# A change to a kernel

A Trainium2 kernel in raw Bass for eight cores. Each change is traced through the code before it is run; then its result is given, and at the end why.

## The inputs

From the reference program:

~~~python
kernel_name = 'mk_seq_preln_d2_jaxref_1024_c0d6e6'
~~~

The reference program's inputs, by name, type and shape, before any split over the cores:

~~~text
L0_attn_x: float32 [16, 2048, 1024]
L0_attn_W_dq: float32 [1024, 256]
L0_attn_W_uq: float32 [256, 1024]
L0_attn_W_dkv: float32 [1024, 256]
L0_attn_W_uk: float32 [256, 1024]
L0_attn_W_uv: float32 [256, 1024]
L0_attn_W_o: float32 [1024, 1024]
L0_ffn_gate_w: float32 [1024, 8]
L0_ffn_gate_b: float32 [8]
L0_ffn_expert_w: float32 [8, 1024, 1024]
L0_ffn_expert_b: float32 [8, 1024]
L1_attn_ln_gamma: float32 [1024]
L1_attn_ln_beta: float32 [1024]
L1_attn_W_qkv: float32 [3072, 1024]
L1_attn_b_qkv: float32 [3072]
L1_attn_W_out: float32 [1024, 1024]
L1_attn_b_out: float32 [1024]
L1_ffn_Wq: float32 [1024, 1024]
L1_ffn_Wk: float32 [1024, 1024]
L1_ffn_Wv: float32 [1024, 1024]
L1_ffn_Wo: float32 [1024, 1024]
L1_ffn_Ws1: float32 [1024, 256]
L1_ffn_bs1: float32 [256]
L1_ffn_Ws2: float32 [256, 1]
L1_ffn_bs2: float32 [1]
~~~

## The kernel

This version passes the check below. Parts that the changes do not touch are left out, as marked.

~~~python
import math
import numpy as np
import concourse.bass as bass
import concourse.mybir as mybir
from concourse.bass_utils import run_bass_kernel_spmd
F32 = mybir.dt.float32
BF16 = mybir.dt.bfloat16
AF = mybir.ActivationFunctionType
ALU = mybir.AluOpType
AX = mybir.AxisListType
S = 2048
DM = 1024
# ... lines 13 to 15 left out
NE = 8
GS = 16
NT = S // 128
EPS = 1e-5
# ... lines 20 to 63 left out
    for hp in range(8):
# ... lines 65 to 95 left out
P0, P1, P2, P3, P4, P5, P6, P_END = (0, 16384, 32768, 40960, 53248, 59392,
                                     63488, 67584)
WOUT_SPLIT = 6
LAG = 1
SUM_LAG = 3
class Ev:
    def __init__(self, sem, n, by=1, off=0):
        self.sem, self.n, self.by, self.off = sem, n, by, off
    def upto(self, seq, i):
        return (seq * self.n + self.off + i + 1) * self.by
class Eng:
# ... lines 107 to 110 left out
        self.order = nc.alloc_semaphore(name + "_order")
        self.n = 0
    def wait_ge(self, ev, seq, i):
        self._at_least(ev.sem, ev.upto(seq, i))
    def after(self, n):
        self._at_least(self.order, n)
# ... lines 117 to 123 left out
    def go(self, ins):
        if self.held is not None:
            ins._wait_ge(*self.held)
            self.held = None
        return ins
    def own(self, ins):
        self.go(ins).then_inc(self.order)
        self.n += 1
        return self.n
    def dma(self, dst, src, ev):
        if self.held is not None:
            self.e.wait_ge(*self.held)
            self.held = None
        self.e.dma_start(dst, src).then_inc(ev.sem, 16)
class Plan:
    def __init__(self, causal, mm_k, mm_v, run):
        self.slots = []
        for hp in range(8):
# ... lines 142 to 153 left out
        for i in full:
            kt = self.slots[i][2]
            if kt % run:
                self.adds[i] = len(self.adds)
            if kt % run == run - 1:
                self.sums_at[i + SUM_LAG].append((self.n_runs, i))
                for j in range(run):
# ... lines 161 to 169 stand in the diff
        def proj(hp):
            k = [(("k", hp, q), j, mm_k, 1.0)
# ... lines 172 to 174 left out
            if hp == 0:
                pair, t0, t1 = 0, 0, 16
            elif hp % 2 == 1:
                pair, t0, t1 = hp // 2 + 1, 0, 8 if hp < 7 else 0
            else:
                pair, t0, t1 = hp // 2, 8, 16
            v = [(("v", pair, t), j, 2 * mm_v, 0.5)
                 for t in range(t0, t1, 2) for j in range(2 * mm_v)]
            nk = [(("nk", hp, 0), j, 4, 0.25) for j in range(4)]
            nq = [(("nq", hp, 0), j, 4, 0.25) for j in range(4)]
            nb = [(("nb", hp, 0), j, 2, 1.0 - 0.75 * j) for j in range(2)]
            h = len(v) // 2
            return k + q[:2 * mm_k] + nk + q[2 * mm_k:] + v[:h] + nq + v[h:] + nb
        def take(units, into, i):
            u = units.pop(0)
            g, j, m, cost = u
# ... lines 191 to 222 stand in the diff
        self.n_groups = len(self.order)
class Core:
    def __init__(self, nc, n_seq):
# ... lines 226 to 233 left out
        self.bn = a("bn", [128, 4 * 12], F32).ap()
        self.mv = a("mv", [128, NT * 2], F32).ap()
        self.lnv = a("lnv", [128, NT * 2], F32).ap()
        self.rs = a("rs", [128, NT * 2], F32).ap()
        self.hs = a("hs", [128, NT * 2], F32).ap()
        self.cst = a("cst", [128, 8], F32).ap()
# ... lines 240 to 253 left out
        self.psb = self.ps.bitcast(BF16)
# ... lines 255 to 265 left out
        self.x_d = nc.dram_tensor("x", [n_seq, S, DM], F32,
                                  kind="ExternalInput").ap()
        self.out_d = nc.dram_tensor("out", [n_seq, S, DM], F32,
                                    kind="ExternalOutput").ap()
        self.plan = (Plan(True, 2, 2, 2), Plan(False, 8, 8, 4))
        self.rows_d = nc.dram_tensor("row_sums", [2, 2, 512], F32).ap()
        self.events()
    def ev(self, name, n, by=1):
        return Ev(self.nc.alloc_semaphore(name), n, by)
    def two(self, name, n0, n1, by=1):
        sem = self.nc.alloc_semaphore(name)
        return Ev(sem, n0 + n1, by), Ev(sem, n0 + n1, by, n0)
    def events(self):
        ev, two = self.ev, self.two
        d = lambda name, n=1: ev("dma_" + name, n, 16)
        self.d_auxf, self.d_auxb = d("auxf"), d("auxb")
        self.d_vl1, self.d_gwf, self.d_gb = d("vl1"), d("gwf"), d("gb")
        self.d_blo = d("blo")
# ... lines 284 to 290 stand in the diff
        self.d_w1o = d("w1o")
# ... lines 292 to 297 left out
        p0, p1 = self.plan
        self.t_sc = two("scores", p0.n, p1.n)
        self.t_ex = two("exps", p0.n, p1.n)
        self.t_cx = two("contexts", p0.n, p1.n)
# ... lines 302 to 309 left out
        self.t_cn = two("ctx_scaled", 32, 32)
        self.t_fl = two("fill", p0.n_groups, p1.n_groups)
        self.t_fe = two("fill_out", p0.n_groups, p1.n_groups)
        self.t_sq = two("squares", 64, 64)
        self.t_m8 = two("norm_cols", 16, 16)
        self.t_gv = two("guard_sq", 8, 8)
# ... lines 316 to 322 stand in the diff
        self.c_be = ev("c_be", 1)
        self.c_g, self.c_gf = ev("c_gate", 16), ev("c_gate_read", 4)
        self.c_gl, self.c_ge = ev("c_logit", 4), ev("c_gexp", 4)
        self.c_w = ev("c_w", 4)
        self.c_w16, self.c_wt, self.c_wtv = ev("c_w16", 4), ev("c_wt", 4), ev("c_wtv", 4)
        self.c_x, self.c_xe = ev("c_expert", 256), ev("c_expert_add", 256)
# ... lines 329 to 335 stand in the diff
        self.f_gt, self.f_gtv = ev("f_gt", 2), ev("f_gtv", 2)
        self.f_h, self.f_ss = ev("f_h", 1), ev("f_ss", 1)
# ... lines 338 to 346 left out
    def pl(self, off, w, p0=0, p1=128):
        return self.pool[p0:p1, off:off + w]
    def plf(self, off, w, p0=0, p1=128):
        return self.poolf[p0:p1, off // 2:off // 2 + w]
# ... lines 351 to 354 left out
    def x(self, t, c0=0, w=DM):
        return self.xres[:, t * DM + c0:t * DM + c0 + w]
    @staticmethod
    def kbuf(hp):
        return P3 + (hp % 2) * 2048
# ... lines 360 to 365 stand in the diff
    def acc(self, L, r):
# ... lines 367 to 373 left out
    def sp_row_sums(self, sp, s, L):
        for g in range(32):
# ... lines 376 to 384 left out
            if g:
                sp.wait_ge(self.t_cn[L], s, g - 1)
# ... lines 387 to 389 left out
    def sp_program(self, e):
# ... lines 391 to 394 left out
        for s in range(self.n_seq):
# ... lines 396 to 413 left out
            sp.wait_ge(self.t_cx[1], s, p1.n - 1)
# ... lines 415 to 423 left out
    def pool_bv(self, po, s, pair):
        p1 = self.plan[1]
        if pair >= 2:
            po.wait_ge(self.t_fe[1], s, p1.groups[("v", pair - 2, 14)])
        else:
            po.wait_ge(self.t_fe[1], s - 1, p1.groups[("v", pair + 2, 14)])
        h = (pair % 2) * 256
        po.dma(self.bvb[:, h:h + 256],
               self.d["b_l1v"][0][pair * 256:pair * 256 + 256]
               .partition_broadcast(128), self.d_bv[pair % 2])
    def pool_program(self, e):
        po = Eng(self.nc, e, "gpsimd")
        po.dma(self.auxb, self.d["aux_b"], self.d_auxb)
        p1 = self.plan[1]
        for s in range(self.n_seq):
            po.wait_ge(self.f_s, s - 1, 31)
# ... lines 440 to 459 stand in the diff
                    po.dma(self.pl(P4 + (hp % 2) * 2048, 2048),
                           self.d["w_l1qk"][hp + 2], self.d_wqk[hp % 2])
                if hp % 2 == 0 and hp < 6:
                    pair = hp // 2
                    po.wait_ge(self.t_fl[1], s, p1.groups[("v", pair, 14)])
                    po.dma(self.pl(P4 + 4096, 2048), self.d["w_l1v"][pair + 1],
                           self.d_wv)
                    self.pool_bv(po, s, pair + 1)
# ... lines 468 to 476 stand in the diff
            po.dma(self.pl(P1 + 14336, 2048), self.d["aux_e"], self.d_exm)
# ... lines 478 to 486 left out
    def transp8(self, pe, bank, src):
        for c in range(8):
            ins = pe.go(pe.e.matmul(self.bankb(bank, 128, c * 128),
                                    src[:, c * 128:c * 128 + 128], self.idb,
                                    start=True, stop=True, is_transpose=True))
        return ins
# ... lines 493 to 525 left out
    def pe_fill(self, pe, s, L, unit, wide=False):
        (kind, n, m), j, end = unit
# ... lines 528 to 530 left out
        if j == 0:
            if f >= 2:
                pe.wait_ge(self.t_fe[L], s, f - 2)
# ... lines 534 to 540 stand in the diff
                w = P1 + (10240 if kind == "k" else 8192)
                src = P1 + (4096 if kind == "k" else 0)
# ... lines 543 to 546 left out
                rhs = self.pl(src + j * 2048 + qb * 512, 512)
# ... lines 548 to 554 stand in the diff
            ins = self.pe_halves(pe, self.bank(b), lhsT, rhs, j == 0, end, wide)
        elif kind == "v":
            pair, t = n, m
            k = 2 if L == 0 else 8
            h, c = j // k, j % k
            if L == 0:
# ... lines 561 to 564 left out
                rhs = self.pl(P1 + 12288 + c * 1024 + pair * 256, 256)
# ... lines 566 to 577 stand in the diff
                start=True, stop=True, tile_position=(0, 32 * j)))
        elif kind == "nb":
# ... lines 580 to 584 left out
        else:
            t, oh = n, m
            if j == 0:
                pe.wait_ge(self.d_w0o if L == 0 else self.d_w1o, s, 0)
                pe.wait_ge(self.t_cn[L], s, (WOUT_SPLIT - 1) * 4 + t // 4)
# ... lines 590 to 595 left out
    def pe_scores(self, pe, s, L, i):
        plan = self.plan[L]
        hp, qb, kt, nkt, r, c0 = plan.slots[i]
# ... lines 599 to 604 left out
        else:
            pe.wait_ge(self.c_xe, s, 255)
        pe.wait_ge(self.t_fe[L], s, plan.groups[("q", hp, 3)])
# ... lines 608 to 623 left out
    def pe_sums(self, pe, s, L, g, src, c0, start, stop):
        if start:
            if g:
                pe.wait_ge(self.t_zc[L], s, g - 1)
# ... lines 628 to 635 stand in the diff
                self.bank(5, w, c0, 64 * h, 64 * h + 64), self.ones[:, 0:64],
# ... lines 637 to 639 left out
    def pe_contexts(self, pe, s, L, i):
        plan = self.plan[L]
        hp, qb, kt, nkt, r, c0 = plan.slots[i]
# ... lines 643 to 657 stand in the diff
                self.bank(4, w, c0, 64 * h, 64 * h + 64),
                self.pl(self.vbuf(pair) + kt * 256 + (hp % 2) * 128 + h * 64, 64),
# ... lines 660 to 664 left out
        ins.then_inc(self.t_cx[L].sem)
    def pe_run_sums(self, pe, s, L, i):
        plan = self.plan[L]
        for r, j in plan.sums_at[i]:
            hp, qb, kt, nkt = plan.slots[j][0:4]
            pe.wait_ge(self.t_ad[L], s, plan.adds[j])
            self.pe_sums(pe, s, L, hp * 4 + qb, self.acc(L, r), 0,
                         kt == plan.run - 1, kt == nkt - 1
                         ).then_inc(self.t_sm[L].sem)
# ... lines 674 to 679 stand in the diff
            for u in plan.pre[i]:
                self.pe_fill(pe, s, L, u)
# ... lines 682 to 689 left out
            if begins:
                self.pe_contexts(pe, s, L, i - LAG)
        for i in range(plan.n + LAG, plan.n + 8):
# ... lines 693 to 700 stand in the diff
        def wo2(t):
            for oh in range(2):
                if t:
                    pe.wait_ge(self.c_woa, s, 2 * (t - 1) + oh)
                else:
                    pe.wait_ge(self.t_ex[0], s, p0.n - 1)
                pe.wait_ge(self.t_cn[0], s, 28 + t // 4)
# ... lines 708 to 713 left out
        def transposes(t):
            if t == 0:
                pe.wait_ge(self.t_fe[0], s, p0.n_groups - 1)
            else:
                pe.wait_ge(self.c_thv, s, t - 1)
            pe.wait_ge(self.c_hi, s, t)
            self.transp8(pe, 6, self.pl(P5 + (t % 2) * 1024, 1024)
                         ).then_inc(self.c_th.sem)
            if t:
                pe.wait_ge(self.c_tlv, s, t - 1)
            pe.wait_ge(self.c_lo, s, t)
            self.transp8(pe, 7, self.pl(P5 + 2048 + (t % 2) * 1024, 1024)
                         ).then_inc(self.c_tl.sem)
        def gate(t):
            b, j = 4 + (t // 4) % 2, t % 4
            if j == 0:
                if t >= 8:
                    pe.wait_ge(self.c_gf, s, t // 4 - 2)
                else:
                    pe.wait_ge(self.t_ce[0], s, 31)
            pe.wait_ge(self.s_gw, 0, 0)
            pe.wait_ge(self.c_tlv, s, t)
            pe.wait_ge(self.c_thv, s, t)
            for c in range(8):
                pe.go(pe.e.matmul(self.bank(b, 16, j * 16),
                                  self.pl(P1 + c * 2048 + t * 128, 128),
                                  self.gw[:, c * 16:c * 16 + 16],
                                  start=c == 0, stop=False))
            for c in range(8):
                ins = pe.go(pe.e.matmul(self.bank(b, 8, j * 16),
                                        self.pl(lot(t) + c * 128, 128),
                                        self.gw[:, c * 16:c * 16 + 8],
                                        start=False, stop=c == 7))
# ... lines 747 to 753 stand in the diff
                        pe.wait_ge(self.c_xe, s, i - 2)
                    else:
                        pe.wait_ge(self.t_ex[0], s, p0.n - 1)
                else:
                    b = i % 4
                    if i < 36:
                        pe.wait_ge(self.c_xe, s, 30 + i % 2)
# ... lines 761 to 772 stand in the diff
            bank = 4 + q % 2
            pe.wait_ge(self.c_gf, s, 2 + q % 2)
            pe.wait_ge(self.c_wtv, s, q - 2) if q >= 2 else None
# ... lines 776 to 782 left out
        def bias(t):
            for nh in range(2):
                if t:
                    pe.wait_ge(self.c_ba, s, 2 * (t - 1) + nh)
# ... lines 787 to 789 left out
                pe.wait_ge(self.c_be, s, 0)
                pe.wait_ge(self.c_wtv, s, t // 4)
                pe.go(pe.e.matmul(self.bank(6 + nh),
                                  self.pl(wt16 + t * 128, 128, 0, 16),
                                  self.pl(be16 + nh * 512, 512, 0, 16),
                                  start=True, stop=True)).then_inc(self.c_b.sem)
        lag = 8
# ... lines 797 to 826 stand in the diff
        gtb, qt, kt, vg = P5, P5 + 1024, P5 + 2048, P5 + 3072
        at, o2, sq = P1, P1 + 4096, P1 + 6144
        ctg, exm = P4 + 4096, P1 + 14336
        p1 = self.plan[1]
        for k in range(NT + 3):
            if k < NT:
                for oh in range(2):
                    if k:
                        pe.wait_ge(self.f_woa, s, 2 * (k - 1) + oh)
                    else:
                        pe.wait_ge(self.t_ex[1], s, p1.n - 1)
                    pe.wait_ge(self.s_brow, 0, 0)
                    pe.wait_ge(self.t_cn[1], s, 28 + k // 4)
# ... lines 840 to 952 left out
    def act_program(self, e):
        ac = Eng(self.nc, e, "scalar")
        ac.wait_ge(self.s_cst, 0, 1)
        for s in range(self.n_seq):
            self.act_pre(ac, s)
            self.act_attention(ac, s, 0)
# ... lines 959 to 964 stand in the diff
        ln = self.lnv.rearrange("p (w t) -> p w t", w=2)[:, which, 2 * g:2 * g + 2]
        rs = self.rs[:, which * NT + 2 * g:which * NT + 2 * g + 2]
        n = ac.own(ac.e.activation(ln.unsqueeze(2), var, AF.Ln,
                                   bias=self.cst[:, which:which + 1],
                                   scale=1.0 if which == 0 else float(1.0 + EPS)))
        ac.after(n)
        ins = ac.go(ac.e.activation(rs, ln, AF.Exp, bias=0.0, scale=-0.5))
        if out is not None:
            ins.then_inc(out.sem)
# ... lines 974 to 1006 left out
        ac.go(ac.e.activation(v, w, AF.Exp, bias=0.0, scale=0.5)
              ).then_inc(self.t_gr[L].sem)
    def act_attention(self, ac, s, L):
        plan = self.plan[L]
        self.act_guard(ac, s, L, 0)
        for i in range(plan.n):
# ... lines 1013 to 1016 left out
            at = self.pl(P5 + (i % 4) * 1024, 1024).rearrange(
                "p (h c) -> p h c", h=2)
            if i >= 4:
                ac.wait_ge(self.t_cx[L], s, i - 4)
# ... lines 1021 to 1025 left out
            ac.go(ac.e.activation(at[:, :, c0:512], src, AF.Exp,
                                  bias=self.negc[:, hp % 2:hp % 2 + 1],
                                  scale=1.0)).then_inc(self.t_ex[L].sem)
            if i in plan.guard_at:
                self.act_guard(ac, s, L, plan.guard_at[i])
    def act_experts(self, ac, s):
# ... lines 1032 to 1038 stand in the diff
                ac.go(ac.e.copy(
# ... lines 1040 to 1057 stand in the diff
                    self.gt[:, 32:64].rearrange("p (t n) -> p t n", n=8),
                    self.gt[:, 0:32].rearrange("p (t n) -> p t n", n=8),
                    AF.Exp, bias=0.0, scale=1.0)).then_inc(self.c_ge.sem)
        for q in range(4):
            ac.wait_ge(self.c_wt, s, q)
            b = 4 + q % 2
# ... lines 1064 to 1071 stand in the diff
                for c in range(8):
# ... lines 1073 to 1079 stand in the diff
                ins.then_inc(self.u_ev.sem)
            if g < 8:
# ... lines 1082 to 1084 left out
    def act_groups(self, ac, s):
        gt = self.gt
        qt, kt, vg = P5 + 1024, P5 + 2048, P5 + 3072
        at, rz, o2, sq = P1, P1 + 2048, P1 + 4096, P1 + 6144
# ... lines 1089 to 1092 left out
        ac.go(ac.e.activation(self.plf(sq, 128), self.bank(5, 128), AF.Exp,
                              bias=gt[:, 2:3], scale=1.0)).then_inc(self.f_pe.sem)
        ac.wait_ge(self.f_g, s, NT - 1)
        for i, (dst0, sc) in enumerate(((qt, 0.125), (kt, 1.0))):
            for hh in range(2):
                ac.wait_ge(self.f_qk, s, 2 * i + hh)
                ac.go(ac.e.activation(self.pl(dst0 + hh * 512, 512),
                                      self.bank(2 * i + hh), AF.Copy, bias=0.0,
                                      scale=sc)).then_inc(self.f_qkv.sem)
# ... lines 1102 to 1126 left out
        dv = Eng(self.nc, e, "vector")
# ... lines 1128 to 1157 left out
    def dve_stats(self, dv, g, out):
        for t in (2 * g, 2 * g + 1):
            b = self.bn[:, (t % 4) * 12:(t % 4) * 12 + 12]
            dv.own(dv.e.bn_stats(b[:, 0:6], self.x(t, 0, 512)))
            n = dv.own(dv.e.bn_stats(b[:, 6:12], self.x(t, 512, 512)))
            dv.after(n)
            ins = dv.go(dv.e.bn_aggr(self.mv[:, 2 * t:2 * t + 2], b))
        ins.then_inc(out.sem)
    def dve_apply(self, dv, t, dst, which, out):
        dv.go(dv.e.tensor_scalar(
            dst, self.x(t), self.mv[:, 2 * t:2 * t + 1],
            self.rs[:, which * NT + t:which * NT + t + 1],
            ALU.subtract, ALU.mult)).then_inc(out.sem)
# ... lines 1171 to 1181 left out
        p1 = self.plan[L]
# ... lines 1183 to 1198 left out
        (kind, n, m), j, end = unit
        plan = self.plan[L]
# ... lines 1201 to 1245 left out
        elif kind in ("nk", "nq"):
# ... lines 1247 to 1275 left out
        plan = self.plan[L]
        if i not in plan.adds:
            return
        hp, qb, kt = plan.slots[i][0:3]
# ... lines 1280 to 1298 left out
        plan = self.plan[L]
# ... lines 1300 to 1309 left out
    def dve_scale(self, dv, s, L, g):
        hp, qb = g // 4, g % 4
        qc = P0 if L == 0 else P1
        dv.wait_ge(self.t_ce[L], s, g)
        dv.wait_ge(self.d_rb[L], s, 2 * g + 1)
        dv.go(dv.e.tensor_tensor(
            self.pl(qc + hp * 2048 + qb * 512, 512), self.cc(L, g), self.wide(L),
            ALU.mult)).then_inc(self.t_cn[L].sem)
    def dve_attention(self, dv, s, L):
        plan = self.plan[L]
# ... lines 1320 to 1322 left out
        ends = {i: s[0] * 4 + s[1] for i, s in enumerate(plan.slots)
# ... lines 1324 to 1336 stand in the diff
                    self.dve_fill(dv, s, L, u)
# ... lines 1338 to 1340 left out
                self.dve_guard(dv, s, L, plan.guard_at[i - 1])
# ... lines 1342 to 1349 stand in the diff
        g = self.gt
        def wo2(t):
            for oh in range(2):
                dv.wait_ge(self.t_fe[0], s, p0.groups[("w", t, oh)])
                dv.wait_ge(self.c_wo, s, 2 * t + oh)
# ... lines 1355 to 1379 stand in the diff
            bh = self.pl(be16, 1024, 0, 16)
# ... lines 1381 to 1388 left out
            dv.go(dv.e.scalar_tensor_tensor(bh, bh, self.mhl[0:16, 0:1], blo,
                                            ALU.mult, ALU.add)
                  ).then_inc(self.c_be.sem)
        def gating(q):
# ... lines 1393 to 1429 left out
            dv.go(dv.e.tensor_tensor(w, l, bc(rw), ALU.mult)).then_inc(self.c_w.sem)
# ... lines 1431 to 1433 left out
            dv.go(dv.e.tensor_copy(w2[:, :, 0], w))
# ... lines 1435 to 1441 stand in the diff
                    dv.wait_ge(self.c_woa, s, 2 * t + nh)
# ... lines 1443 to 1449 stand in the diff
                    xs, self.bank(b), self.w32[:, t * 8 + ex:t * 8 + ex + 1], xs,
                    ALU.mult, ALU.add)).then_inc(self.c_xe.sem)
        def bias(t):
            for nh in range(2):
                dv.wait_ge(self.c_xe, s, 32 + 2 * t + nh)
                dv.wait_ge(self.c_b, s, 2 * t + nh)
                xs = self.x(t, nh * 512, 512)
                dv.go(dv.e.tensor_tensor(xs, xs, self.bank(6 + nh), ALU.add)
                      ).then_inc(self.c_ba.sem)
        lag = 8
# ... lines 1460 to 1466 stand in the diff
                    self.pl(P1, 16384).rearrange("p (c n) -> p c n", c=8)[
# ... lines 1468 to 1493 stand in the diff
            if t >= 4:
                dv.wait_ge(self.u_tr, s, t - 4)
            else:
                dv.wait_ge(self.c_tl, s, 15)
            self.dve_apply(dv, t, self.pl(P5 + (t % 4) * 1024, 1024), 1, self.u_x)
        hs = self.hs[:, 2 * g:2 * g + 2]
        hm = self.hs[:, NT + 2 * g:NT + 2 * g + 2]
        mean = self.mv.rearrange("p (t two) -> p t two", two=2)[
# ... lines 1502 to 1516 stand in the diff
        g32, gt32 = P6, P6 + 2048
        gtb, qt, kt = P5, P5 + 1024, P5 + 2048
        rz, o2, sq = P1 + 2048, P1 + 4096, P1 + 6144
        ctg = P4 + 4096
        for k in range(NT):
            for oh in range(2):
                dv.wait_ge(self.t_fe[1], s, p1.groups[("w", k, oh)])
                dv.wait_ge(self.f_wo, s, 2 * k + oh)
# ... lines 1525 to 1530 stand in the diff
            self.dve_stats(dv, k // 2, self.f_stat)
            dv.wait_ge(self.f_rs, s, k // 2)
            for t in (k - 1, k):
                if t >= 4:
                    dv.wait_ge(self.f_g, s, t - 4)
                else:
                    dv.wait_ge(self.t_cx[1], s, p1.n - 1)
                    dv.wait_ge(self.t_cn[1], s, 31)
                self.dve_apply(dv, t, self.plf(P5 + (t % 4) * 2048, 1024), 0,
                               self.f_x)
        dv.wait_ge(self.f_g, s, NT - 1)
        dv.go(dv.e.tensor_copy(self.plf(g32, 512), self.bank(0)))
        dv.go(dv.e.tensor_copy(self.plf(g32 + 1024, 512), self.bank(1))
# ... lines 1544 to 1663 left out
~~~

## The check

Each version is built for the chip and then run in the instruction-level simulator with its race detector on. The run must end, and the outputs must be finite and agree with the reference within bounds. A version can fail by a data race, a semaphore race, a deadlock, NaN or inf, wrong values, a read of memory that it has not written, or a refusal by the build. The simulator fills memory that was never written with NaN and refuses most reads of bytes that still belong to an earlier tile.

## Change 1, to the kernel above

~~~diff
--- before.py
+++ after.py
@@ -161,9 +161,8 @@
                     self.run_of[i - j] = self.n_runs
                 self.n_runs += 1
         self.groups = {}
+        self.square_no = {}
         self.order = []
-        work = {hp: sum(512 - s[5] for s in self.slots if s[0] == hp)
-                for hp in range(8)}
         self.pre = [[] for _ in range(n + LAG)]
         self.post = [[] for _ in range(n + LAG)]
         self.guard_at = {}
@@ -191,32 +190,59 @@
             if j == 0:
                 self.groups[g] = len(self.order)
                 self.order.append(g)
+                if g[0] in "kq":
+                    self.square_no[g] = len(self.square_no)
             if g[0] == "nb" and j == 1:
                 self.guard_at[min(i + 3, self.last.get((g[1] - 1, 3), 0))] = g[1]
             into.append((g, j, j == m - 1))
             return cost
-        self.init = []
+        def group(kind, m):
+            return [u for u in first if u[0] == (kind, 0, m)]
         first = proj(0)
-        while first:
-            take(first, self.init, -9)
+        self.early, self.init = [], []
+        if causal:
+            order = [("k", q) for q in range(4)] + [("q", q) for q in range(4)]
+            order += [("nk", 0), ("nq", 0), ("v", 0), ("nb", 0), ("v", 2)]
+        else:
+            for q in range(3):
+                units, self_q = group("k", q), []
+                while units:
+                    take(units, self_q, -9)
+                self.early.append(self_q)
+            order = [("q", 0), ("q", 1), ("q", 2), ("v", 0), ("k", 3), ("q", 3),
+                     ("nk", 0), ("nq", 0), ("v", 2), ("nb", 0)]
+        for kind, m in order:
+            units = group(kind, m)
+            while units:
+                take(units, self.init, -9)
         del self.guard_at[-6]
+        for t in range(4, NT, 2):
+            units = group("v", t)
+            half = len(units) // 2
+            while units:
+                take(units, self.post[t - 4 + (len(units) <= half)], 0)
         wout = [(("w", t, oh), j, WOUT_SPLIT, 1.0) for t in range(NT)
                 for oh in range(2) for j in range(WOUT_SPLIT)]
-        at_hp, left = -1, []
+        at_hp, left, at = -1, [], 0
         for i in range(n):
             hp = self.slots[i][0]
             if hp != at_hp:
                 at_hp = hp
                 left = proj(hp + 1) if hp < 7 else wout
                 units = sum(u[3] for u in left) * (1.0 if hp < 7 else 0.75)
-                rate = units / (work[hp] - 6 * 512)
-                credit = 0.0
+                late = 12 if hp == 0 or (hp == 7 and not causal) else 0
+                at = i + late
+                rate = units / (sum(512 - s[5] for s in self.slots[at:]
+                                    if s[0] == hp) - 6 * 512)
             if i + 1 < n and self.slots[i + 1][0] != hp:
                 while left:
                     take(left, self.pre[i], i)
-            credit += rate * (512 - self.slots[i][5])
-            while credit > 0 and left:
-                credit -= take(left, self.post[i], i)
+            if i == at:
+                credit = 0.0
+            if i >= at:
+                credit += rate * (512 - self.slots[i][5])
+                while credit > 0 and left:
+                    credit -= take(left, self.post[i], i)
         self.flush = []
         while left:
             take(left, self.flush, n)
@@ -284,7 +310,7 @@
         self.d_x = [d(f"x{b}") for b in range(8)]
         self.d_out = [d(f"out{b}") for b in range(8)]
         self.d_w0a, self.d_w0b, self.d_w0o = d("w0a"), d("w0b"), d("w0o")
-        self.d_exp = (d("exp_even", 4), d("exp_odd", 4))
+        self.d_exp = [d(f"exp_{b}", 2) for b in range(4)]
         self.d_be = d("be", 2)
         self.d_wqk = (d("wqk_even", 4), d("wqk_odd", 4))
         self.d_wv, self.d_bv = d("wv", 4), (d("bv_even", 2), d("bv_odd", 2))
@@ -316,7 +342,7 @@
         self.t_gr = two("guard_root", 8, 8)
         self.t_ng = two("guard", 8, 8)
         self.c_wo, self.c_woa = ev("c_wo", 32), ev("c_woa", 32)
-        self.c_stat, self.c_rs = ev("c_stat", 8), ev("c_rs", 8)
+        self.c_stat = ev("c_stat", 16)
         self.c_x32, self.c_hi, self.c_lo = ev("c_x32", 16), ev("c_hi", 16), ev("c_lo", 16)
         self.c_th, self.c_thv = ev("c_th", 16), ev("c_thv", 16)
         self.c_tl, self.c_tlv = ev("c_tl", 16), ev("c_tlv", 16)
@@ -329,7 +355,7 @@
         self.c_b, self.c_ba = ev("c_bias", 32), ev("c_bias_add", 32)
         self.u_stat, self.u_rs = ev("u_stat", 8), ev("u_rs", 8)
         self.u_x, self.u_tr, self.u_ev = ev("u_x", 16), ev("u_tr", 16), ev("u_ev", 8)
-        self.u_res = ev("u_res", 16)
+        self.u_hs, self.u_res = ev("u_hs", 8), ev("u_res", 16)
         self.f_wo, self.f_woa = ev("f_wo", 32), ev("f_woa", 32)
         self.f_stat, self.f_rs = ev("f_stat", 8), ev("f_rs", 8)
         self.f_x, self.f_g, self.f_g32 = ev("f_x", 16), ev("f_groups", 16), ev("f_g32", 1)
@@ -360,6 +386,14 @@
     @staticmethod
     def vbuf(pair):
         return P3 + 4096 + (pair % 2) * 4096
+    EXPERT_AT = (P3, P2, P0, P0 + 8192, P0, P0 + 8192, P3 + 4096, P2)
+    EXPERT_BUF = (0, 1, 2, 3, 2, 3, 0, 1)
+    EXPERT_USE = (0, 0, 0, 0, 1, 1, 1, 1)
+    @staticmethod
+    def nth(ex, t, nh):
+        if ex < 6:
+            return ex * 32 + 2 * t + nh
+        return 192 + 4 * t + 2 * (ex - 6) + nh
     @staticmethod
     def temp(L):
         return P4 if L == 0 else P2
@@ -440,20 +474,24 @@
             po.dma(self.pl(P4, 4096), self.d["w_l0a"], self.d_w0a)
             po.dma(self.pl(P1 + 8192, 6144), self.d["w_l0b"], self.d_w0b)
             po.dma(self.pl(P2, 8192), self.d["w_l0o"], self.d_w0o)
-            for ex in range(NE):
+            for ex in (0, 1, 2, 3, 6, 7, 4, 5):
                 if ex == 0:
-                    po.wait_ge(self.t_cx[0], s, self.plan[0].n - 1)
-                elif ex == 1:
+                    po.wait_ge(self.t_cn[0], s, 31)
+                elif ex < 4:
                     po.wait_ge(self.c_wo, s, 31)
                 else:
-                    po.wait_ge(self.c_x, s, 32 * (ex - 1) - 1)
-                po.dma(self.pl(P3 if ex % 2 == 0 else P2, 8192),
-                       self.d["w_exp"][ex], self.d_exp[ex % 2])
-            po.wait_ge(self.c_x, s, 255)
-            po.dma(self.pl(P4, 2048), self.d["w_l1qk"][0], self.d_wqk[0])
-            po.dma(self.pl(P4 + 4096, 2048), self.d["w_l1v"][0], self.d_wv)
-            po.dma(self.pl(P4 + 2048, 2048), self.d["w_l1qk"][1], self.d_wqk[1])
-            self.pool_bv(po, s, 0)
+                    po.wait_ge(self.c_be, s, 0)
+                    po.wait_ge(self.c_x, s, self.nth(ex - 6 if ex > 5 else ex - 2,
+                                                     15, 1))
+                po.dma(self.pl(self.EXPERT_AT[ex], 8192), self.d["w_exp"][ex],
+                       self.d_exp[self.EXPERT_BUF[ex]])
+                if ex == 7:
+                    po.wait_ge(self.c_b, s, 31)
+                    po.dma(self.pl(P4, 2048), self.d["w_l1qk"][0], self.d_wqk[0])
+                    po.dma(self.pl(P4 + 4096, 2048), self.d["w_l1v"][0], self.d_wv)
+                    po.dma(self.pl(P4 + 2048, 2048), self.d["w_l1qk"][1],
+                           self.d_wqk[1])
+                    self.pool_bv(po, s, 0)
             for hp in range(8):
                 if hp < 6:
                     po.wait_ge(self.t_fl[1], s, p1.groups[("q", hp, 3)])
@@ -468,9 +506,8 @@
             po.wait_ge(self.t_fl[1], s, p1.groups[("nb", 7, 0)])
             po.dma(self.pl(P0, 8192), self.d["w_l1o"], self.d_w1o)
             po.dma(self.pl(P0 + 8192, 8192), self.d["w_fq"], self.d_fq)
-            po.wait_ge(self.t_cx[1], s, p1.n - 1)
+            po.wait_ge(self.t_cn[1], s, 31)
             po.dma(self.pl(P3, 8192), self.d["w_fv"], self.d_fv)
-            po.wait_ge(self.t_cn[1], s, 31)
             po.dma(self.pl(P2, 8192), self.d["w_fk"], self.d_fk)
             po.wait_ge(self.f_wo, s, 31)
             po.dma(self.pl(P0, 8192), self.d["w_fo"], self.d_fo)
@@ -534,7 +571,7 @@
             elif L == 0:
                 pe.wait_ge(self.a_tev, s, 15)
             else:
-                pe.wait_ge(self.u_ev, s, 7)
+                pe.wait_ge(self.c_ba, s, 31)
         if kind in "kq":
             hp, qb = n, m
             if L == 0:
@@ -548,7 +585,7 @@
             else:
                 if j == 0:
                     pe.wait_ge(self.d_wqk[hp % 2], s, hp // 2)
-                    pe.wait_ge(self.u_ev, s, 7)
+                    pe.wait_ge(self.u_ev, s, 2 * qb + 1)
                 lhsT = self.pl(P4 + (hp % 2) * 2048
                                + (1024 if kind == "k" else 0) + j * 128, 128)
                 rhs = self.pl(P0 + j * 2048 + qb * 512, 512)
@@ -566,12 +603,13 @@
             else:
                 if j == 0:
                     pe.wait_ge(self.d_wv, s, pair)
+                    pe.wait_ge(self.u_ev, s, t // 2)
                 lhsT = self.pl(P0 + c * 2048 + (t + h) * 128, 128)
                 rhs = self.pl(P4 + 4096 + c * 256, 256)
             ins = self.pe_halves(pe, self.bank(b, 256, 256 * h), lhsT, rhs,
                                  c == 0, c == k - 1, wide)
         elif kind in ("nk", "nq"):
-            pe.wait_ge(self.t_sq[L], s, 8 * n + 4 * (kind == "nq") + j)
+            pe.wait_ge(self.t_sq[L], s, self.plan[L].square_no[(kind[1], n, j)])
             ins = pe.go(pe.e.matmul(
                 self.bank(b, p0=32 * j, p1=32 * j + 32), self.ones[:, 0:32],
                 self.pl(P6 + 2048 * (kind == "nq") + j * 512, 512),
@@ -628,8 +666,7 @@
             elif L == 0:
                 pe.wait_ge(self.f_add, s - 1, 31)
             else:
-                pe.wait_ge(self.c_gf, s, 3)
-                pe.wait_ge(self.c_wtv, s, 3)
+                pe.wait_ge(self.u_ev, s, 7)
         w = 512 - c0
         for h in range(2):
             ins = pe.go(pe.e.matmul(
@@ -643,15 +680,14 @@
         at = P5 + (i % 4) * 1024
         w = 512 - c0
         pair, g = hp // 2, hp * 4 + qb
-        pe.wait_ge(self.t_fe[L], s, plan.groups[("v", pair, 14)])
+        pe.wait_ge(self.t_fe[L], s, plan.groups[("v", pair, kt - kt % 2)])
         if kt == 0:
             if g:
                 pe.wait_ge(self.t_ce[L], s, g - 1)
             elif L == 0:
                 pe.wait_ge(self.f_add, s - 1, 31)
             else:
-                pe.wait_ge(self.c_gf, s, 3)
-                pe.wait_ge(self.c_wtv, s, 3)
+                pe.wait_ge(self.u_ev, s, 7)
         pe.wait_ge(self.t_ex[L], s, i)
         for h in range(2):
             ins = pe.go(pe.e.matmul(
@@ -674,6 +710,8 @@
     def pe_attention(self, pe, s, L):
         plan = self.plan[L]
         for u in plan.init:
+            if L == 1 and u[0:2] == (("k", 0, 3), 0):
+                self.pe_l1_transposes(pe, s, 7)
             self.pe_fill(pe, s, L, u, True)
         self.pe_scores(pe, s, L, 0)
         for i in range(plan.n + LAG):
@@ -693,8 +731,18 @@
             self.pe_run_sums(pe, s, L, i)
         for u in plan.flush:
             self.pe_fill(pe, s, L, u, True)
+    def pe_l1_transposes(self, pe, s, h):
+        for j in range(2):
+            t = 2 * h + j
+            if h:
+                pe.wait_ge(self.u_ev, s, h - 1)
+            else:
+                pe.wait_ge(self.c_gf, s, 3)
+                pe.wait_ge(self.c_wtv, s, 3)
+            pe.wait_ge(self.u_x, s, t)
+            self.transp8(pe, 4 + j, self.pl(P5 + (t % 4) * 1024, 1024)
+                         ).then_inc(self.u_tr.sem)
     def pe_experts(self, pe, s):
-        ew = lambda ex: P3 if ex % 2 == 0 else P2
         lot = lambda t: P4 + (t % 2) * 1024
         be16, wt16 = P4 + 2048, P4 + 3072
         p0 = self.plan[0]
@@ -747,7 +795,7 @@
             ins.then_inc(self.c_g.sem)
         def expert(ex, t):
             for nh in range(2):
-                i = ex * 32 + t * 2 + nh
+                i = self.nth(ex, t, nh)
                 if ex == 0:
                     b = i % 2
                     if i >= 2:
@@ -761,12 +809,12 @@
                         pe.wait_ge(self.c_woa, s, 31)
                     else:
                         pe.wait_ge(self.c_xe, s, i - 4)
-                pe.wait_ge(self.d_exp[ex % 2], s, ex // 2)
+                pe.wait_ge(self.d_exp[self.EXPERT_BUF[ex]], s, self.EXPERT_USE[ex])
                 pe.wait_ge(self.c_thv, s, t)
                 for c in range(8):
                     ins = pe.go(pe.e.matmul(
                         self.bank(b), self.pl(P1 + c * 2048 + t * 128, 128),
-                        self.pl(ew(ex) + c * 1024 + nh * 512, 512),
+                        self.pl(self.EXPERT_AT[ex] + c * 1024 + nh * 512, 512),
                         start=c == 0, stop=c == 7))
                 ins.then_inc(self.c_x.sem)
         def weights_t(q):
@@ -797,30 +845,27 @@
         for k in range(NT + lag):
             if k < NT:
                 wo2(k)
-            if 0 <= k - 2 < NT:
-                transposes(k - 2)
             if 0 <= k - 3 < NT:
-                gate(k - 3)
+                transposes(k - 3)
+            if 0 <= k - 4 < NT:
+                gate(k - 4)
             if k >= lag:
                 expert(0, k - lag)
         for q in range(4):
             weights_t(q)
-        for ex in range(1, NE - 1):
+        for ex in range(1, 6):
             for t in range(NT):
                 expert(ex, t)
                 if ex == 1:
                     bias(t)
-        for k in range(NT + 6):
-            if k < NT:
-                expert(NE - 1, k)
-            h = (k - 1) // 2 - 2
-            if k % 2 == 1 and 0 <= h < 8:
-                for j in range(2):
-                    t = 2 * h + j
-                    pe.wait_ge(self.u_ev, s, h - 1) if h else pe.wait_ge(self.c_ba, s, 31)
-                    pe.wait_ge(self.u_x, s, t)
-                    self.transp8(pe, 6 + j, self.pl(P5 + (t % 4) * 1024, 1024)
-                                 ).then_inc(self.u_tr.sem)
+        for t in range(NT):
+            expert(6, t)
+            expert(7, t)
+            if t % 2 == 1 and t > 1:
+                self.pe_l1_transposes(pe, s, (t - 1) // 2 - 1)
+            if t in (6, 10, 14):
+                for u in self.plan[1].early[(t - 6) // 4]:
+                    self.pe_fill(pe, s, 1, u, True)
     def pe_groups(self, pe, s):
         fq, fk, fv, fo = P0 + 8192, P2, P3, P0
         g32, gt32 = P6, P6 + 2048
@@ -959,6 +1004,28 @@
             self.act_experts(ac, s)
             self.act_attention(ac, s, 1)
             self.act_groups(ac, s)
+    def act_tile_norm(self, ac, s, t):
+        ln, rs = self.lnv[:, t:t + 1], self.rs[:, t:t + 1]
+        x32 = self.plf(P6 + (t % 2) * 2048, 1024)
+        ac.wait_ge(self.c_stat, s, t)
+        n = ac.own(ac.e.activation(ln, self.mv[:, 2 * t + 1:2 * t + 2], AF.Ln,
+                                   bias=self.cst[:, 0:1], scale=1.0))
+        ac.after(n)
+        n = ac.own(ac.e.activation(rs, ln, AF.Exp, bias=0.0, scale=-0.5))
+        ac.after(n)
+        n = ac.own(ac.e.activation(self.hs[:, NT + t:NT + t + 1],
+                                   self.hs[:, t:t + 1], AF.Identity, bias=0.0,
+                                   scale=rs))
+        ac.after(n)
+        ac.wait_ge(self.c_lo, s, t - 2) if t >= 2 else ac.wait_ge(
+            self.t_cx[0], s, self.plan[0].n - 1)
+        ac.go(ac.e.activation(x32, self.x(t), AF.Identity,
+                              bias=self.hs[:, NT + t:NT + t + 1], scale=rs)
+              ).then_inc(self.c_x32.sem)
+        ac.wait_ge(self.c_th, s, t - 2) if t >= 2 else None
+        ac.wait_ge(self.c_x32, s, t)
+        ac.go(ac.e.copy(self.pl(P5 + (t % 2) * 1024, 1024), x32)
+              ).then_inc(self.c_hi.sem)
     def act_rstd(self, ac, g, which, out):
         var = self.mv.rearrange("p (t two) -> p t two", two=2)[
             :, 2 * g:2 * g + 2, 1:2]
@@ -1032,7 +1099,9 @@
         lot = lambda t: P4 + (t % 2) * 1024
         wt16 = P4 + 3072
         for k in range(NT + 8):
-            t = k - 2
+            if 1 <= k <= NT:
+                self.act_tile_norm(ac, s, k - 1)
+            t = k - 3
             if 0 <= t < NT:
                 ac.wait_ge(self.c_g, s, t - 2) if t >= 2 else None
                 ac.wait_ge(self.c_tl, s, t)
@@ -1040,18 +1109,7 @@
                     self.pl(lot(t), 1024).rearrange("p (c n) -> p c n", c=8),
                     self.bankb(7).rearrange("p (c n) -> p c n", c=8))
                     ).then_inc(self.c_tlv.sem)
-            if k < NT and k % 2 == 1:
-                g = k // 2
-                ac.wait_ge(self.c_stat, s, g)
-                self.act_rstd(ac, g, 0, self.c_rs)
-                for t in (2 * g, 2 * g + 1):
-                    ac.wait_ge(self.c_th, s, t - 2) if t >= 2 else ac.wait_ge(
-                        self.t_cx[0], s, self.plan[0].n - 1)
-                    ac.wait_ge(self.c_x32, s, t)
-                    ac.go(ac.e.copy(self.pl(P5 + (t % 2) * 1024, 1024),
-                                    self.plf(P6 + (t % 2) * 2048, 1024))
-                          ).then_inc(self.c_hi.sem)
-            kg = k - 3
+            kg = k - 4
             if 0 <= kg < NT and kg % 4 == 3:
                 ac.wait_ge(self.c_gl, s, kg // 4)
                 ac.go(ac.e.activation(
@@ -1064,8 +1122,8 @@
             ac.go(ac.e.copy(self.pl(wt16 + q * 512, 512, 0, 16),
                             self.psb[0:16, b * 1024:b * 1024 + 512])
                   ).then_inc(self.c_wtv.sem)
-        for g in range(8 + 3):
-            h = g - 2
+        for g in range(8 + 1):
+            h = g - 1
             if 0 <= h < 8:
                 ac.wait_ge(self.d_vl1, 0, 0)
                 ac.wait_ge(self.u_tr, s, 2 * h + 1)
@@ -1073,7 +1131,7 @@
                     ins = ac.go(ac.e.activation(
                         self.pl(P0 + c * 2048 + h * 256, 256).rearrange(
                             "p (j n) -> p j n", j=2),
-                        self.psb[:, 6 * 1024:8 * 1024].rearrange(
+                        self.psb[:, 4 * 1024:6 * 1024].rearrange(
                             "p (j n) -> p j n", j=2)[:, :, c * 128:c * 128 + 128],
                         AF.Identity, bias=self.vl1[:, 8 + c:9 + c],
                         scale=self.vl1[:, c:c + 1]))
@@ -1324,13 +1382,18 @@
                 if plan.last[s[0:2]] == i}
         rows_lag = LAG if L == 0 else SUM_LAG
         for i in range(plan.n + 16):
+            if i == plan.n + LAG:
+                for u in plan.flush:
+                    self.dve_fill(dv, s, L, u)
+            if L == 1 and i % 24 == 20 and i // 24 < NT:
+                self.dve_residual(dv, s, i // 24)
             if i - LAG in ends:
                 self.dve_copy_sums(dv, s, L, ends[i - LAG], i - LAG)
             if i - rows_lag in ends:
                 self.dve_copy_rows(dv, s, L, ends[i - rows_lag], i - rows_lag)
             if i - rows_lag - 3 in ends:
                 self.dve_reciprocal(dv, s, L, ends[i - rows_lag - 3])
-            if i - rows_lag - 9 in ends:
+            if i - rows_lag - 9 in ends and ends[i - rows_lag - 9] < 31:
                 self.dve_scale(dv, s, L, ends[i - rows_lag - 9])
             if i < plan.n + LAG:
                 for u in plan.pre[i]:
@@ -1342,8 +1405,6 @@
             if i < plan.n + LAG:
                 for u in plan.post[i]:
                     self.dve_fill(dv, s, L, u)
-        for u in plan.flush:
-            self.dve_fill(dv, s, L, u)
     def dve_experts(self, dv, s):
         p0 = self.plan[0]
         be16 = P4 + 2048
@@ -1355,25 +1416,25 @@
                 xs = self.x(t, oh * 512, 512)
                 dv.go(dv.e.tensor_tensor(xs, xs, self.bank(2 + oh), ALU.add)
                       ).then_inc(self.c_woa.sem)
-        def norm(k):
-            dv.wait_ge(self.c_woa, s, 4 * k + 3)
-            self.dve_stats(dv, k, self.c_stat)
-            dv.wait_ge(self.c_rs, s, k)
-            for t in (2 * k, 2 * k + 1):
-                x32 = self.plf(P6 + (t % 2) * 2048, 1024)
-                if t >= 2:
-                    dv.wait_ge(self.c_hi, s, t - 2)
-                    dv.wait_ge(self.c_lo, s, t - 2)
-                else:
-                    dv.wait_ge(self.t_cn[0], s, 31)
-                self.dve_apply(dv, t, x32, 0, self.c_x32)
-                dv.wait_ge(self.c_tl, s, t - 2) if t >= 2 else None
-                dv.wait_ge(self.c_x32, s, t)
-                dv.wait_ge(self.c_hi, s, t)
-                dv.go(dv.e.tensor_tensor(
-                    self.pl(P5 + 2048 + (t % 2) * 1024, 1024), x32,
-                    self.pl(P5 + (t % 2) * 1024, 1024), ALU.subtract)
-                    ).then_inc(self.c_lo.sem)
+        def stats(t):
+            b = self.bn[:, (t % 4) * 12:(t % 4) * 12 + 12]
+            dv.wait_ge(self.c_woa, s, 2 * t + 1)
+            dv.own(dv.e.bn_stats(b[:, 0:6], self.x(t, 0, 512)))
+            n = dv.own(dv.e.bn_stats(b[:, 6:12], self.x(t, 512, 512)))
+            dv.after(n)
+            n = dv.own(dv.e.bn_aggr(self.mv[:, 2 * t:2 * t + 2], b))
+            dv.after(n)
+            dv.go(dv.e.tensor_scalar(self.hs[:, t:t + 1],
+                                     self.mv[:, 2 * t:2 * t + 1], -1.0, None,
+                                     ALU.mult)).then_inc(self.c_stat.sem)
+        def low(t):
+            dv.wait_ge(self.c_tl, s, t - 2) if t >= 2 else None
+            dv.wait_ge(self.c_hi, s, t)
+            dv.go(dv.e.tensor_tensor(
+                self.pl(P5 + 2048 + (t % 2) * 1024, 1024),
+                self.plf(P6 + (t % 2) * 2048, 1024),
+                self.pl(P5 + (t % 2) * 1024, 1024), ALU.subtract)
+                ).then_inc(self.c_lo.sem)
         def bias_rows():
             braw = self.plf(P3 + 8192, 1024, 0, 16)
             blo = self.plf(P3 + 10240, 1024, 0, 16)
@@ -1435,7 +1496,7 @@
             dv.go(dv.e.tensor_copy(w2[:, :, 1], w)).then_inc(self.c_w16.sem)
         def expert(ex, t):
             for nh in range(2):
-                i = ex * 32 + t * 2 + nh
+                i = self.nth(ex, t, nh)
                 b = i % 2 if ex == 0 else i % 4
                 if ex == 0:
                     dv.wait_ge(self.c_w, s, t // 4)
@@ -1443,7 +1504,7 @@
                 elif ex == 2:
                     dv.wait_ge(self.c_ba, s, 2 * t + nh)
                 else:
-                    dv.wait_ge(self.c_xe, s, i - 32)
+                    dv.wait_ge(self.c_xe, s, self.nth(ex - 1, t, nh))
                 dv.wait_ge(self.c_x, s, i)
                 xs = self.x(t, nh * 512, 512)
                 dv.go(dv.e.scalar_tensor_tensor(
@@ -1460,7 +1521,12 @@
         for k in range(NT + lag):
             if k < NT:
                 wo2(k)
-            t = k - 2
+                stats(k)
+            if k == 2:
+                self.dve_scale(dv, s, 0, 31)
+            if 0 <= k - 2 < NT:
+                low(k - 2)
+            t = k - 3
             if 0 <= t < NT:
                 dv.wait_ge(self.c_th, s, t)
                 dv.go(dv.e.tensor_copy(
@@ -1468,26 +1534,27 @@
                         :, :, t * 128:t * 128 + 128],
                     self.bankb(6).rearrange("p (c n) -> p c n", c=8))
                     ).then_inc(self.c_thv.sem)
-            if k < NT and k % 2 == 1:
-                norm(k // 2)
-            if k == 2:
+            if k == 3:
                 bias_rows()
-            if k >= 3 and k - 3 < NT and (k - 3) % 4 == 3:
-                gating((k - 3) // 4)
+            if k >= 4 and k - 4 < NT and (k - 4) % 4 == 3:
+                gating((k - 4) // 4)
             if k >= lag:
                 expert(0, k - lag)
-        for ex in range(1, NE - 1):
+        for ex in range(1, 6):
             for t in range(NT):
                 expert(ex, t)
                 if ex == 1:
                     bias(t)
-        for k in range(NT + 6):
-            if k < NT:
-                expert(NE - 1, k)
-            if k % 2 == 1 and k < NT:
-                self.dve_l1_norm(dv, s, (k - 1) // 2)
+        for t in range(NT):
+            expert(6, t)
+            if t in (7, 11, 15):
+                for u in self.plan[1].early[(t - 7) // 4]:
+                    self.dve_fill(dv, s, 1, u)
+            expert(7, t)
+            if t % 2 == 1:
+                self.dve_l1_norm(dv, s, (t - 1) // 2)
     def dve_l1_norm(self, dv, s, g):
-        dv.wait_ge(self.c_xe, s, 224 + 4 * g + 3)
+        dv.wait_ge(self.c_xe, s, self.nth(7, 2 * g + 1, 1))
         self.dve_stats(dv, g, self.u_stat)
         dv.wait_ge(self.u_rs, s, g)
         for t in (2 * g, 2 * g + 1):
@@ -1502,15 +1569,15 @@
             :, 2 * g:2 * g + 2, 0:1]
         rs = self.rs[:, 2 * g:2 * g + 2]
         dv.own(dv.e.tensor_scalar(hs, rs, 1.0, None, ALU.add))
-        n = dv.own(dv.e.tensor_tensor(hm.unsqueeze(2), mean, rs.unsqueeze(2),
-                                      ALU.mult))
-        dv.after(n)
-        for t in (2 * g, 2 * g + 1):
-            dv.wait_ge(self.u_x, s, t)
-            dv.go(dv.e.tensor_scalar(
-                self.x(t), self.x(t), self.hs[:, t:t + 1],
-                self.hs[:, NT + t:NT + t + 1], ALU.mult, ALU.subtract)
-                ).then_inc(self.u_res.sem)
+        dv.go(dv.e.tensor_tensor(hm.unsqueeze(2), mean, rs.unsqueeze(2),
+                                 ALU.mult)).then_inc(self.u_hs.sem)
+    def dve_residual(self, dv, s, t):
+        dv.wait_ge(self.u_hs, s, t // 2)
+        dv.wait_ge(self.u_x, s, t)
+        dv.go(dv.e.tensor_scalar(
+            self.x(t), self.x(t), self.hs[:, t:t + 1],
+            self.hs[:, NT + t:NT + t + 1], ALU.mult, ALU.subtract)
+            ).then_inc(self.u_res.sem)
     def dve_groups(self, dv, s):
         gt = self.gt
         p1 = self.plan[1]
@@ -1525,6 +1592,8 @@
                 xs = self.x(k, oh * 512, 512)
                 dv.go(dv.e.tensor_tensor(xs, xs, self.bank(2 + oh), ALU.add)
                       ).then_inc(self.f_woa.sem)
+            if k == 2:
+                self.dve_scale(dv, s, 1, 31)
             if k % 2 == 0:
                 continue
             dv.wait_ge(self.f_woa, s, 2 * k + 1)
~~~

### Trace

1. Hunks in order.
- Plan: adds `square_no`, `early`, a new `init` order, hp 0 `v` groups spread into `post`, and `late`.
- Semaphores: `d_exp` becomes four of 2, `c_stat` 16, `c_rs` goes, `u_hs` is new.
- Addresses: `EXPERT_AT`, `EXPERT_BUF`, `EXPERT_USE`, `nth`.
- Pool: expert DMAs reordered, w_l1 DMAs moved after expert 7, `w_fv` gated by `t_cn[1]` 31.
- PE fill waits: `c_ba` 31, `u_ev` per column block, `square_no`; sums and contexts wait `u_ev` 7; contexts wait per `v` group.
- PE: layer-1 transposes move to banks 4 and 5; the expert loop ends with 6 and 7 interleaved and early fills.
- ACT: `act_tile_norm` writes x32 (P6) and hi (P5); evacuation reads banks 4 and 5.
- DVE: flush fills move, residuals move into layer-1 attention, `dve_scale` of g = 31 leaves attention and lands at `k == 2` of the experts and groups loops; `stats` and `low` replace `norm`.

2. Plan order. For L=1, `early` takes k 0..2 and `init` takes q0, q1, q2, v0, k3, q3, nk, nq, v2, nb. The remaining `v` groups 4..14 go to `post[0]`..`post[11]`, and hp 1 units start at slot 12 through `late = 12`. Group numbers therefore rise in issue order. With 16 units in v4, `len(units) <= half` sends eight to `post[0]` and eight to `post[1]`. The nb unit at i = -9 sets `guard_at[-6]`, which `del self.guard_at[-6]` removes. Context kt = 14 of hp 0 comes at PE i = 15, after v14 in `post[11]`. The orders agree.

3. Expert buffers. Does expert 6 at P3+4096..P3+12288 overwrite the bias rows at P3+8192 and P3+10240 too soon? Pool waits `c_be` 0 and `c_x` 31 first, and `c_be` is raised by the instruction in `bias_rows` that reads `blo`. Expert 7 on P2 waits `c_x` 63, the last of expert 1. Experts 4 and 5 on P0 wait the last of 2 and 3. Each of the four semaphores has uses 0 and 1, and the second DMA is issued only after matmuls that waited for the first. The count of two per sequence holds.

4. Expert numbering. `nth(6,0,0)` = 192, `nth(7,0,0)` = 194, `nth(6,1,0)` = 196, `nth(7,15,1)` = 255. PE and DVE both visit 6 then 7 per t, so `c_x` and `c_xe` rise by one each time, and the wait `i - 4` guards banks i%4.

5. Is the x32 write on ACT at P6 ordered after earlier uses? For t < 2 it waits `t_cx[0]` at n-1, which follows the PE reads of the squares in P6. From t = 2 it waits `c_lo` t-2, the DVE reader, which itself waited `c_hi` t-2, the ACT copy of t-2. The operands of `rs` and `hs` are separated by `ac.after(n)`. Nothing wrong is visible here.

6. L1 transposes and early fills. PE runs h = 0 at t = 3, h = 1 at t = 5, and h = 6 at t = 15. The early k0 fill at t = 6 waits `u_ev` 1, which ACT raises at g = 2 after `u_tr` 3. ACT's g = 2 evacuation needs no DVE step beyond t = 4: norm 1 (t = 3), and the expert adds of t = 4 for which PE's experts of t = 5 wait. DVE takes that fill at t = 7 after expert 6. The third fill at PE t = 14 needs `u_ev` 5, with h = 5 transposed at t = 13. For h = 7, the call precedes k3 in `init`. Banks 4 and 5 are freed by `c_gf` 3 and `c_wtv` 3 at h = 0 and by `u_ev` h-1 later. No cycle arises.

7. `dve_scale` of g = 31, layer 0. Attention now skips it through `ends[i - rows_lag - 9] < 31`. In `dve_experts`, k = 0, 1, 2 run `wo2` and `stats`, then `self.dve_scale(dv, s, 0, 31)`. PE `wo2(t)` waits `t_cn[0]` 28 + t//4, so 31 is first needed at t = 12. Apart from DVE's own order semaphore, `stats` waits only `c_woa`. The old DVE wait `dv.wait_ge(self.t_cn[0], s, 31)` went away with `norm`. Layer 0 therefore proceeds.

8. The same move in layer 1. In `dve_groups` the new call is `if k == 2: self.dve_scale(dv, s, 1, 31)`. Does anything on DVE need `t_cn[1]` 31 before k = 2?
- k = 0: two `f_woa` adds, then `if k % 2 == 0: continue`.
- k = 1: two adds, the wait on `f_woa` 3, `dve_stats(dv, 0, self.f_stat)`, the wait on `f_rs` 0, then `for t in (k - 1, k)`, giving t = 0 and 1.
- For t = 0 the test `if t >= 4` is false, so the else branch runs `dv.wait_ge(self.t_cx[1], s, p1.n - 1)` and `dv.wait_ge(self.t_cn[1], s, 31)`.
Those lines lie just after the last hunk and are unchanged.

9. The value asked for: `two("ctx_scaled", 32, 32)` gives offset 32 for layer 1, so at s = 0 the wait is for 0*64 + 32 + 31 + 1 = 64. Attention has scaled g = 0..30, which leaves 32 + 31 = 63. The 64th increment is `t_cn[L]` in `dve_scale` for g = 31, on the DVE queue behind this wait. The Trainium skill describes VectorE's queue as strict FIFO, so the k = 2 instructions cannot pass it.

10. Could another place supply the increment? The only printed `then_inc(self.t_cn[L].sem)` is in `dve_scale`, and its printed calls are attention (g < 31) and the two `k == 2` lines. The body of `_at_least` is left out, but 64 has not been observed earlier on DVE, so there is no ground for dropping the wait. PE at group k = 0 needs only `t_cn[1]` 28, so DVE does reach k = 1.

11. Remaining places. `dve_residual` runs at i = 20 + 24t, and the last, t = 15, is i = 380, within L1's 512 slots; it waits `u_hs` and `u_x`. Pool's `w_fv` and `w_fk` DMAs also wait `t_cn[1]` 31 and would join the same stall.

12. Weighing. No race is established in the printed lines. The DVE self-wait at k = 1 of `dve_groups` is met on every schedule in the first sequence: a wait for 64 with 63 reached and the last increment behind it on the same queue. The forecast is a deadlock.

Verdict before the run: it deadlocks (chance of passing: 3 in 100).

### Result

The version deadlocked.

~~~text
DeadlockException: Deadlock detected!
simulate(): machine quiescent with 31 timeline(s) still parked — deadlock:
  core 0 I-12530: parked on SemWait { wait: SyncWait { sync_type: semaphore, id: 203, ant_name: Some("f_woa"), wait_mode: sem_ge_imm, wait_value: Some(5), wait_reg: None }, receive_overhead_ns: 29 }
  core 0 I-1327: parked on SemWait { wait: SyncWait { sync_type: semaphore, id: 164, ant_name: Some("ctx_scaled"), wait_mode: sem_ge_imm, wait_value: Some(64), wait_reg: None }, receive_overhead_ns: 8 }
  core 0 I-26972: parked on SemWait { wait: SyncWait { sync_type: semaphore, id: 204, ant_name: Some("f_stat"), wait_mode: sem_ge_imm, wait_value: Some(2), wait_reg: None }, receive_overhead_ns: 8 }
[cut]
~~~

## Trying a fix

Steps 8 and 9 found it: `ctx_scaled`, parked at `wait_value: Some(64)`, is DVE's k = 1 wait. PE's `f_woa` 5 and ACT's `f_stat` 2 follow; the message is cut. A repair must scale g = 31 before that wait; k == 1 keeps the deferral and the wait.

~~~diff
--- before.py
+++ after.py
@@ -1593,5 +1593,5 @@
                 dv.go(dv.e.tensor_tensor(xs, xs, self.bank(2 + oh), ALU.add)
                       ).then_inc(self.f_woa.sem)
-            if k == 2:
+            if k == 1:
                 self.dve_scale(dv, s, 1, 31)
             if k % 2 == 0:
~~~

At k = 1 the scale call stands before `dve_stats` and the wait for 64, so 63 becomes 64 first. Its own waits, `t_ce[1]` and `d_rb[1]`, rest on attention work already issued and on g = 30. PE needs only 28 up to k = 3. No count or address changes. The new risk is a race or stall in the groups phase that the deadlock hid; layer 0 has already run through. Chance of passing: 87 in 100.

The patched version passed the check.

The run confirms that scaling g = 31 at k = 1 clears the deadlock; the patched version was not run on a chip. The patch cures the fault and gives up one trip of deferral. "A repair must scale g = 31 before that wait" is too strong: taking the wait out of that branch would also break the cycle, though whether the writes behind it would still be safe rests on left-out lines. Reading the parked 64 as DVE's and `f_stat` as ACT's guesses: the message names no engine, and Pool waits for 64 too. What the try says of the scale call's own waits, `t_ce[1]` and `d_rb[1]`, rests on lines that are left out in part; the passing run shows that both are met at k = 1.

## Why change 1 failed

An engine that runs its queue in order cannot meet a wait whose last increment stands behind that wait. The rule comes from the code's order and the Trainium skill's PSUM page, which makes the VectorE queue strict FIFO. In the kernel before the change, attention issued scale 31 before `dve_groups`, and that protected the wait. A chip would hang too, though no chip was run.

The trace in hindsight. Steps 8 and 9 decided it, and they hold.

Step 10 noted that the body of `_at_least` is left out. The passing run settles that DVE's wait was not dropped, since moving the scale call ahead of it cured the deadlock; the parked wait for 64 alone could be Pool's. Steps 5 and 6 rest partly on left-out lines (any use of P6 beyond the printed `nk` and `nq` reads, ACT's `if g < 8:` body). The stall reached `dve_groups`, so the layer 0 and transpose orders of steps 6 and 7 did complete in the first sequence, and the patched version passed with them unchanged. Step 11 named Pool's wait as joining the stall, not as a second fault.

To carry over. When an increment is moved later on an engine, search the unchanged lines of that engine's program between the old and new places for a wait that needs that count, directly or through another engine that waits for it, and compute its value for the first trips of the loop.
